# Layer-1 edge walk: summing the three bf16 parts of the node terms in PSUM and reading them there in the logits chain

A Trainium2 kernel in raw Bass, reviewed for correctness before it was run.

## The reference

~~~python
import numpy as np
import jax
import jax.numpy as jnp
def _softmax(x, axis=-1):
    return jax.nn.softmax(x, axis=axis)
def _gelu(x):
    return jax.nn.gelu(x, approximate=True)
def _silu(x):
    return jax.nn.silu(x)
def _sigmoid(x):
    return jax.nn.sigmoid(x)
def _layernorm(x, axis=-1, eps=1e-05):
    m = jnp.mean(x, axis=axis, keepdims=True)
    v = jnp.var(x, axis=axis, keepdims=True)
    return (x - m) / jnp.sqrt(v + eps)
def _scatter_add(tgt, idx, src, axis=0):
    return tgt.at[idx].add(src)
def _segment_sum(src, seg, n):
    return jax.ops.segment_sum(src, seg, n)
kernel_name = 'mk_gps_d1_gnn_r8_5834b6'
def setup_inputs(seed: int=0):
    np.random.seed(seed)
    _w = jnp.asarray
    def _rec_inputs():
        import jax
        import jax.numpy as jnp
        _gk = jax.random.key(seed)
        x = -0.0001074 + 0.9999 * jax.random.normal(jax.random.fold_in(_gk, 1), (6250, 256), jnp.float32)
        _s = jax.random.randint(jax.random.fold_in(_gk, 2), (50000,), 0, 6250, jnp.int32)
        _d = jax.random.randint(jax.random.fold_in(_gk, 3), (50000,), 0, 6250, jnp.int32)
        _loop = jnp.arange(6250, dtype=jnp.int32)
        src = jnp.concatenate([_s, _d, _loop])
        dst = jnp.concatenate([_d, _s, _loop])
        _o = jnp.argsort(dst, stable=True)
        src = src[_o]
        dst = dst[_o]
        return (x, src, dst)
    x, src, dst = _rec_inputs()
    def _L0_gnn_setup():
        import jax, jax.numpy as jnp
        import numpy as np
        N_ENT = 6250
        N_EDGE = 62500
        D = 256
        H1, C1 = (8, 64)
        NEG_SLOPE = 0.2
        LN_EPS = 1e-05
        def _gat_conv(x, edge_index, W, att_src, att_dst, bias, heads, out_ch, concat):
            n = x.shape[0]
            loops = jnp.arange(n)
            src = jnp.concatenate([edge_index[0], loops])
            dst = jnp.concatenate([edge_index[1], loops])
            h = (x @ W).reshape(n, heads, out_ch)
            a_src = jnp.sum(h * att_src[None], axis=-1)
            a_dst = jnp.sum(h * att_dst[None], axis=-1)
            e = jax.nn.leaky_relu(a_src[src] + a_dst[dst], NEG_SLOPE)
            m = jax.lax.stop_gradient(jax.ops.segment_max(e, dst, num_segments=n))
            p = jnp.exp(e - m[dst])
            denom = jax.ops.segment_sum(p, dst, num_segments=n)
            alpha = p / denom[dst]
            out = jax.ops.segment_sum(h[src] * alpha[..., None], dst, num_segments=n)
            out = out.reshape(n, heads * out_ch) if concat else out.mean(axis=1)
            return out + bias
        key = jax.random.key(seed)
        ks = jax.random.split(key, 12)
        s = 0.05
        return {'edge_index': jax.random.randint(ks[0], (2, N_EDGE), 0, N_ENT), 'x': jax.random.normal(ks[1], (N_ENT, D), dtype=jnp.float32), 'ln_w': jnp.ones((D,), jnp.float32), 'ln_b': jnp.zeros((D,), jnp.float32), 'W1': jax.random.normal(ks[2], (D, H1 * C1), dtype=jnp.float32) * s, 'att_src1': jax.random.normal(ks[3], (H1, C1), dtype=jnp.float32) * s, 'att_dst1': jax.random.normal(ks[4], (H1, C1), dtype=jnp.float32) * s, 'b1': jnp.zeros((H1 * C1,), jnp.float32), 'W2': jax.random.normal(ks[5], (H1 * C1, D), dtype=jnp.float32) * s, 'att_src2': jax.random.normal(ks[6], (1, D), dtype=jnp.float32) * s, 'att_dst2': jax.random.normal(ks[7], (1, D), dtype=jnp.float32) * s, 'b2': jnp.zeros((D,), jnp.float32)}
    _L0_gnn_all = _L0_gnn_setup()
    _L0_gnn_in = {k: v for k, v in _L0_gnn_all.items() if k in ('ln_w', 'ln_b', 'W1', 'att_src1', 'att_dst1', 'b1', 'W2', 'att_src2', 'att_dst2', 'b2')}
    del _L0_gnn_all
    def _L0_mix_setup():
        import jax, jax.numpy as jnp
        import numpy as np
        DIM = 256
        HEADS = 4
        DIM_HEAD = 32
        NUM_MEM = 4
        HIDDEN = HEADS * DIM_HEAD
        SCALE = DIM_HEAD ** (-0.5)
        def rmsnorm(x, g):
            n = jnp.linalg.norm(x, axis=-1, keepdims=True)
            return x / jnp.maximum(n, 1e-12) * g * x.shape[-1] ** 0.5
        key = jax.random.key(seed)
        ks = jax.random.split(key, 8)
        B, N = (4, 2048)
        return {'x': jax.random.normal(ks[0], (B, N, DIM), jnp.float32), 't': jax.random.normal(ks[1], (B,), jnp.float32), 'w_qkv': jax.random.normal(ks[2], (DIM, 3 * HIDDEN), jnp.float32) * 0.02, 'mem_kv': jax.random.normal(ks[3], (2, HEADS, DIM_HEAD, NUM_MEM), jnp.float32), 'w_out': jax.random.normal(ks[4], (HIDDEN, DIM), jnp.float32) * 0.02, 'b_out': jnp.zeros((DIM,), jnp.float32), 'g_out': jnp.ones((DIM,), jnp.float32), 'g_pre': jnp.ones((DIM,), jnp.float32)}
    _L0_mix_all = _L0_mix_setup()
    _L0_mix_in = {k: v for k, v in _L0_mix_all.items() if k in ('t', 'w_qkv', 'mem_kv', 'w_out', 'b_out', 'g_out', 'g_pre')}
    del _L0_mix_all
    def _L0_ffn_setup():
        import math
        import jax, jax.numpy as jnp
        import numpy as np
        CAPACITY_FACTOR = 1.25
        key = jax.random.key(seed)
        ks = jax.random.split(key, 5)
        B, L, D, F, E = (8, 1024, 256, 1024, 8)
        h = jax.random.normal(ks[0], (B, L, D), dtype=jnp.float32)
        gate_w = jax.random.normal(ks[1], (D, E), dtype=jnp.float32) * 0.02
        gate_b = jnp.zeros((E,), dtype=jnp.float32)
        w1 = jax.random.normal(ks[2], (E, D, F), dtype=jnp.float32) * (1.0 / math.sqrt(D))
        b1 = jnp.zeros((E, F), dtype=jnp.float32)
        w2 = jax.random.normal(ks[3], (E, F, D), dtype=jnp.float32) * (1.0 / math.sqrt(F))
        b2 = jnp.zeros((E, D), dtype=jnp.float32)
        return {'h': h, 'gate_w': gate_w, 'gate_b': gate_b, 'w1': w1, 'b1': b1, 'w2': w2, 'b2': b2}
    _L0_ffn_all = _L0_ffn_setup()
    _L0_ffn_in = {k: v for k, v in _L0_ffn_all.items() if k in ('gate_w', 'gate_b', 'w1', 'b1', 'w2', 'b2')}
    del _L0_ffn_all
    return {'x': x, 'src': src, 'dst': dst, 'L0_gnn_ln_w': _L0_gnn_in['ln_w'], 'L0_gnn_ln_b': _L0_gnn_in['ln_b'], 'L0_gnn_W1': _L0_gnn_in['W1'], 'L0_gnn_att_src1': _L0_gnn_in['att_src1'], 'L0_gnn_att_dst1': _L0_gnn_in['att_dst1'], 'L0_gnn_b1': _L0_gnn_in['b1'], 'L0_gnn_W2': _L0_gnn_in['W2'], 'L0_gnn_att_src2': _L0_gnn_in['att_src2'], 'L0_gnn_att_dst2': _L0_gnn_in['att_dst2'], 'L0_gnn_b2': _L0_gnn_in['b2'], 'L0_mix_t': _L0_mix_in['t'], 'L0_mix_w_qkv': _L0_mix_in['w_qkv'], 'L0_mix_mem_kv': _L0_mix_in['mem_kv'], 'L0_mix_w_out': _L0_mix_in['w_out'], 'L0_mix_b_out': _L0_mix_in['b_out'], 'L0_mix_g_out': _L0_mix_in['g_out'], 'L0_mix_g_pre': _L0_mix_in['g_pre'], 'L0_ffn_gate_w': _L0_ffn_in['gate_w'], 'L0_ffn_gate_b': _L0_ffn_in['gate_b'], 'L0_ffn_w1': _L0_ffn_in['w1'], 'L0_ffn_b1': _L0_ffn_in['b1'], 'L0_ffn_w2': _L0_ffn_in['w2'], 'L0_ffn_b2': _L0_ffn_in['b2']}
def reference(x, src, dst, L0_gnn_ln_w, L0_gnn_ln_b, L0_gnn_W1, L0_gnn_att_src1, L0_gnn_att_dst1, L0_gnn_b1, L0_gnn_W2, L0_gnn_att_src2, L0_gnn_att_dst2, L0_gnn_b2, L0_mix_t, L0_mix_w_qkv, L0_mix_mem_kv, L0_mix_w_out, L0_mix_b_out, L0_mix_g_out, L0_mix_g_pre, L0_ffn_gate_w, L0_ffn_gate_b, L0_ffn_w1, L0_ffn_b1, L0_ffn_w2, L0_ffn_b2):
    import jax
    import jax.numpy as jnp
    def _L0_gnn_ref(edge_index, x, ln_w, ln_b, W1, att_src1, att_dst1, b1, W2, att_src2, att_dst2, b2):
        import jax, jax.numpy as jnp
        import numpy as np
        N_ENT = 6250
        N_EDGE = 62500
        D = 256
        H1, C1 = (8, 64)
        NEG_SLOPE = 0.2
        LN_EPS = 1e-05
        def _gat_conv(x, edge_index, W, att_src, att_dst, bias, heads, out_ch, concat):
            n = x.shape[0]
            loops = jnp.arange(n)
            src = jnp.concatenate([edge_index[0], loops])
            dst = jnp.concatenate([edge_index[1], loops])
            h = (x @ W).reshape(n, heads, out_ch)
            a_src = jnp.sum(h * att_src[None], axis=-1)
            a_dst = jnp.sum(h * att_dst[None], axis=-1)
            e = jax.nn.leaky_relu(a_src[src] + a_dst[dst], NEG_SLOPE)
            m = jax.lax.stop_gradient(jax.ops.segment_max(e, dst, num_segments=n))
            p = jnp.exp(e - m[dst])
            denom = jax.ops.segment_sum(p, dst, num_segments=n)
            alpha = p / denom[dst]
            out = jax.ops.segment_sum(h[src] * alpha[..., None], dst, num_segments=n)
            out = out.reshape(n, heads * out_ch) if concat else out.mean(axis=1)
            return out + bias
        mu = jnp.mean(x, axis=-1, keepdims=True)
        var = jnp.var(x, axis=-1, keepdims=True)
        h = (x - mu) / jnp.sqrt(var + LN_EPS) * ln_w + ln_b
        h = jax.nn.elu(_gat_conv(h, edge_index, W1, att_src1, att_dst1, b1, H1, C1, True))
        return _gat_conv(h, edge_index, W2, att_src2, att_dst2, b2, 1, D, False)
    def _L0_mix_ref(x, t, w_qkv, mem_kv, w_out, b_out, g_out, g_pre):
        import jax, jax.numpy as jnp
        import numpy as np
        DIM = 256
        HEADS = 4
        DIM_HEAD = 32
        NUM_MEM = 4
        HIDDEN = HEADS * DIM_HEAD
        SCALE = DIM_HEAD ** (-0.5)
        def rmsnorm(x, g):
            n = jnp.linalg.norm(x, axis=-1, keepdims=True)
            return x / jnp.maximum(n, 1e-12) * g * x.shape[-1] ** 0.5
        b, n, c = x.shape
        xn = rmsnorm(x, g_pre)
        qkv = xn @ w_qkv
        q, k, v = jnp.split(qkv, 3, axis=-1)
        def to_heads(z):
            return z.reshape(b, n, HEADS, DIM_HEAD).transpose(0, 2, 3, 1)
        q, k, v = map(to_heads, (q, k, v))
        mk = jnp.broadcast_to(mem_kv[0], (b, HEADS, DIM_HEAD, NUM_MEM))
        mv = jnp.broadcast_to(mem_kv[1], (b, HEADS, DIM_HEAD, NUM_MEM))
        k = jnp.concatenate([mk, k], axis=-1)
        v = jnp.concatenate([mv, v], axis=-1)
        q = jax.nn.softmax(q, axis=-2) * SCALE
        k = jax.nn.softmax(k, axis=-1)
        context = jnp.einsum('bhdn,bhen->bhde', k, v)
        out = jnp.einsum('bhde,bhdn->bhen', context, q)
        out = out.transpose(0, 3, 1, 2).reshape(b, n, HIDDEN)
        out = rmsnorm(out @ w_out + b_out, g_out)
        return out + x
    def _L0_ffn_ref(h, gate_w, gate_b, w1, b1, w2, b2):
        import math
        import jax, jax.numpy as jnp
        import numpy as np
        CAPACITY_FACTOR = 1.25
        B, L, D = h.shape
        E = gate_w.shape[1]
        T = B * L
        C = max(1, math.ceil(CAPACITY_FACTOR * T / E))
        x = h.reshape(T, D)
        logits = x @ gate_w + gate_b
        probs = jax.nn.softmax(logits, axis=-1)
        idx = jnp.argmax(probs, axis=-1)
        prb = jnp.take_along_axis(probs, idx[:, None], axis=1)[:, 0]
        one_hot = jax.nn.one_hot(idx, E, dtype=jnp.float32)
        pos = (jnp.cumsum(one_hot, axis=0) * one_hot).sum(-1).astype(jnp.int32) - 1
        kept = pos < C
        pos_safe = jnp.where(kept, pos, C)
        buf = jnp.zeros((E, C, D), dtype=h.dtype).at[idx, pos_safe].set(x, mode='drop')
        hmid = jax.nn.relu(jnp.einsum('ecd,edf->ecf', buf, w1) + b1[:, None, :])
        ybuf = jnp.einsum('ecf,efd->ecd', hmid, w2) + b2[:, None, :]
        pos_g = jnp.minimum(pos, C - 1)
        y_tok = ybuf[idx, pos_g] * (prb * kept)[:, None]
        y = y_tok.reshape(B, L, D)
        y = jnp.nan_to_num(y, nan=0.0, posinf=10000.0, neginf=-10000.0)
        return y
    edge_index = jnp.stack([src, dst])
    xn = _layernorm(x, axis=-1)
    x = x + _L0_gnn_ref(edge_index, xn, L0_gnn_ln_w, L0_gnn_ln_b, L0_gnn_W1, L0_gnn_att_src1, L0_gnn_att_dst1, L0_gnn_b1, L0_gnn_W2, L0_gnn_att_src2, L0_gnn_att_dst2, L0_gnn_b2) + _L0_mix_ref(xn[None], L0_mix_t, L0_mix_w_qkv, L0_mix_mem_kv, L0_mix_w_out, L0_mix_b_out, L0_mix_g_out, L0_mix_g_pre)[0]
    x = x + _L0_ffn_ref(_layernorm(x, axis=-1)[None], L0_ffn_gate_w, L0_ffn_gate_b, L0_ffn_w1, L0_ffn_b1, L0_ffn_w2, L0_ffn_b2)[0]
    return x
_drawn_inputs = setup_inputs
def setup_inputs(seed=0):
    import zlib
    import numpy as np
    out = dict(_drawn_inputs(seed))
    spreads = {'L0_gnn_ln_w': (1.0, 0.6),
     'L0_gnn_ln_b': (0.0, 0.1),
     'L0_gnn_b1': (0.0, 0.1),
     'L0_gnn_b2': (0.0, 0.1),
     'L0_mix_b_out': (0.0, 0.1),
     'L0_mix_g_out': (1.0, 0.2),
     'L0_mix_g_pre': (1.0, 0.6),
     'L0_ffn_gate_b': (0.0, 0.1),
     'L0_ffn_b1': (0.0, 0.8),
     'L0_ffn_b2': (0.0, 0.8)}
    factors = {'L0_gnn_att_src1': 3.736,
     'L0_gnn_att_dst1': 8.0,
     'L0_gnn_att_src2': 8.0,
     'L0_gnn_att_dst2': 8.0,
     'L0_mix_w_qkv': 8.0,
     'L0_mix_mem_kv': 8.0,
     'L0_mix_w_out': 8.0}
    for name, (base, spread) in spreads.items():
        noise = np.random.default_rng([zlib.crc32(name.encode()), seed]).standard_normal(out[name].shape)
        drawn = base * np.exp(spread * noise) if base else spread * noise
        out[name] = jnp.asarray(drawn.astype(out[name].dtype))
    for name, factor in factors.items():
        out[name] = (out[name] * factor).astype(out[name].dtype)
    return out
~~~

## The kernel before

This version passed the check below.

Parts that the change does not touch are left out, as marked.

~~~python
from contextlib import ExitStack
import math
import concourse.bass as bass
from concourse import mybir
F32 = mybir.dt.float32
I32 = mybir.dt.int32
BF16 = mybir.dt.bfloat16
ALU = mybir.AluOpType
ACT = mybir.ActivationFunctionType
X = mybir.AxisListType.X
RMAX = bass.bass_isa.ReduceOp.max
IndexOn = bass.IndirectOffsetOnAxis
P = 128
N, D = 6250, 256
TILES = -(-N // P)
NP = TILES * P
LAST = N - (TILES - 1) * P
E = 106250
GROUP = 2 * P
GROUPS = -(-E // GROUP)
CROSS = TILES - 1
STEPS = GROUPS + CROSS
SLOTS = 2 * GROUPS + CROSS
KT = 4
PG = GROUPS // KT
VPB = CROSS // KT
PAIRED, ALONE = PG // 2, VPB // 4
BLOCK = PAIRED + ALONE
SEAT = PAIRED // 2
HALF_SLOTS, HALF_STEPS = 4 * SEAT + VPB, 2 * SEAT + VPB
# ... lines 31 to 33 left out
HALF = 4 * C1 + 4
ROW1 = 2 * HALF
ROW2 = D + 2
SLOPE = 0.2
EPS = 1e-5
SPREAD = 60.0
BIG = 2.0 ** 100
MH, MD, MEM = 4, 32, 4
QK = MH * MD
KCH = -(-N // 512)
EXPERTS, FF = 8, 1024
CAP = -(-5 * N // (4 * EXPERTS))
CT = -(-CAP // P)
ROWX = 2 * D + 4
AT_W, AT_ID, AT_R, AT_NM = 2 * D, 2 * D + 1, 2 * D + 2, 2 * D + 3
REC = ROWX - D
NOBODY = float(1 << 20)
# ... lines 51 to 130 left out
def gps_program(nc, x, src, dst, ln_w, ln_b, W1, att_s1, att_d1, b1, W2, att_s2, att_d2, b2,
# ... lines 132 to 134 left out
    with root:
        def dram(name, shape):
            return nc.dram_tensor(name, shape, F32).ap()
# ... lines 138 to 140 left out
        rows16 = nc.dram_tensor("rows16", [SLOTS, P], BF16).ap()
# ... lines 142 to 147 left out
        def allocator(stack):
            def sb(name, shape, dt=F32):
                return stack.enter_context(nc.sbuf_tensor(name, shape, dt))
            def sem(name):
                taken.append(nc.alloc_semaphore(name=name))
# ... lines 153 to 155 left out
        PS = root.enter_context(nc.psum_tensor("PS", [P, 8, 512], F32))
# ... lines 157 to 162 left out
        SRC = sb("SRC", [P, SLOTS + VPB], I32)
        DST = sb("DST", [P, SLOTS + VPB])
        TK = sb("TK", [1, STEPS], I32)
# ... lines 166 to 168 left out
        with ExitStack() as mid:
# ... lines 170 to 174 left out
            ADM = sb1("ADM1", [P, TILES, 2 * H1])
            SELF = sb1("SELF1", [P, TILES, H1])
            ACC = sb1("ACC1", [P, TILES, ROW1])
# ... lines 178 to 187 left out
        with ExitStack() as tokens:
            sbt, _ = allocator(tokens)
            XR = sbt("XR", [P, TILES, ROWX])
# ... lines 191 to 193 left out
            with ExitStack() as mid:
                sb2, _ = allocator(mid)
                ADM = sb2("ADM2", [P, TILES, 2])
                SELF = sb2("SELF2", [P, TILES, 1])
                ACC = sb2("ACC2", [P, TILES, D + 1])
# ... lines 199 to 202 left out
                XB = flat[:, 0:size].rearrange("p (u j n) -> p u j n", u=2, j=CT)
                XN = flat[:, size:size + 2 * CT * D].rearrange("p (u j n) -> p u j n", u=2, j=CT)
# ... lines 205 to 207 left out
PIECES = (4, 6, 11, 12, 16)
SCALAR_OWN, FIRST_OWN = 12, 3
def front(nc, allocator, dev, ACC):
# ... lines 211 to 214 left out
    FROM = [sum(PIECES[:p]) for p in range(len(PIECES) + 1)]
    whole = TILES - 1
    with ExitStack() as st:
        sb, sem = allocator(st)
        xt = ACC[:, :, :].rearrange("p t c -> p (t c)")[:, TILES * (ROW1 - D):].rearrange("p (t d) -> p t d", d=D)
        Y = sb("Y", [P, 4, D])
        YT = sb("YT", [P, 4, 2, P])
        WA = sb("WA", [P, 2, ROW1 + 16])
# ... lines 223 to 237 left out
        SE, DE = sb("SE", [PG, KT, GROUP], I32), sb("DE", [PG, KT, GROUP], I32)
        SF, DF = sb("SF", [PG, KT, GROUP]), sb("DF", [PG, KT, GROUP])
        D16, DV16 = sb("D16", [PG, KT, GROUP], BF16), sb("DV16", [CROSS, P], BF16)
        SEV, DEV = sb("SEV", [CROSS, P], I32), sb("DEV", [CROSS, P], I32)
        SFV, DFV = sb("SFV", [CROSS, P]), sb("DFV", [CROSS, P])
# ... lines 243 to 297 left out
        def _(pool):
# ... lines 299 to 304 left out
            pool.iota(iota_row[:, :], [[1, P]], base=0, channel_multiplier=0,
                      allow_small_or_imprecise_dtypes=True).then_inc(consts, 1)
            pool.iota(lane[:, :], [[0, 1]], base=0, channel_multiplier=1,
                      allow_small_or_imprecise_dtypes=True).then_inc(consts, 1)
            pool.iota(lanes[:, :], [[0, 1]], base=0, channel_multiplier=1,
                      allow_small_or_imprecise_dtypes=True).then_inc(consts, 1)
            pool.wait_ge(slots_ready, 1)
            for part, table in ((SEV, src), (DEV, dst)):
# ... lines 313 to 357 left out
        def _(pe):
# ... lines 359 to 390 left out
            for t in range(TILES):
# ... lines 392 to 397 left out
                if t == 6:
                    pe.wait_ge(tiles_ready, 1)
                    pe.matmul(PS[:, 6, :], ones[0:1, :], tile_f[:, 0:512], start=True, stop=True)
                    pe.matmul(PS[:, 7, 0:2 * GROUPS - 512], ones[0:1, :], tile_f[:, 512:], start=True, stop=True).then_inc(tiles_spread, 1)
                if t == 34:
                    pe.wait_ge(edges_float, 1)
# ... lines 404 to 412 left out
        def _(dve):
            own_, fold_, edge_ = Chain(dve, own), Chain(dve, fold_own), Chain(dve, edge_own)
            def statistics(p, some):
# ... lines 416 to 420 left out
                if some[-1] == b - 1:
                    own_.link(last)
            def spread(p):
                a, b = FROM[p], FROM[p + 1]
                me, mo, ve, vo = (bn[:, a:b, c] for c in (1, 4, 2, 5))
# ... lines 426 to 533 left out
            statistics(0, range(0, FROM[1]))
            spread(0)
            attention(0, lambda: scales(0))
            attention(1)
            statistics(1, range(FROM[1], FROM[2]))
            for t in range(TILES):
                rows(t)
                if t == 0:
                    spread(1)
                if t == 1:
                    scales(1)
# ... lines 545 to 549 left out
                if t in (4, 13, 23):
                    spread((4, 13, 23).index(t) + 2)
                if t in (6, 15, 25):
                    scales((6, 15, 25).index(t) + 2)
# ... lines 554 to 573 left out
            dve.tensor_reduce(extc[:, :], PS[0:2 * H1, 6, 0:P], X, ALU.max).then_inc(ext_most, 1)
def rounds(t, u, ring=2):
    return 16 * ((t - u) // ring) + 16 if isinstance(t, int) else (t - u) * (16 // ring) + 16
def rounds4(t, u):
    return (t - u) * 4 + 16
class Layer:
    def __init__(self, heads, row, wide, banks, logit_cols):
        self.heads = heads
        self.row = row
        self.wide = wide
        self.banks = banks
        self.logit_cols = logit_cols
LAYER1 = Layer(H1, ROW1, ROW1, 2, [256 + a * HALF + j for a in range(2) for j in range(4)])
LAYER2 = Layer(1, ROW2, D + 1, 1, [0])
def walk(nc, allocator, dev, layer, table, AD, ADM, SELF, ACC, arena=None):
    PS, ident, iota_row, ones, SRC, DST, TK = (dev[k] for k in (
        "PS", "ident", "iota_row", "ones", "SRC", "DST", "TK"))
    rows16, lanes = dev["rows16"], dev["lanes"]
    H, W = layer.heads, layer.wide
    tag = f"w{H}_"
    B = 4
    NB = SLOTS // B
    RING = 6
    CHUNK = 3
    assert SLOTS % B == 0
    with ExitStack() as st:
        sb, sem = allocator(st)
        place = sb if arena is None else carver(arena)
        G = place(tag + "G", [P, RING, B, layer.row])
        S = place(tag + "S", [P, RING, B, P])
        DR = sb(tag + "DR", [P, 2, CHUNK, B * P], BF16)
        ST = sb(tag + "ST", [P, 3, B, P], BF16)
        parts = sb(tag + "parts", [P, TILES, 3, 2 * H], BF16)
        node = sb(tag + "node", [P, 2, B, 2 * H])
        rest = sb(tag + "rest", [P, TILES, 2 * H])
        Z = sb(tag + "Z", [P, 2, B, H])
        PW = sb(tag + "PW", [P, RING, B, H])
        SW = None if H > 1 else place(tag + "SW", [P, 2, B, P])
        fetched = [sem(f"{tag}fetched{r}") for r in range(RING)]
        hot = sem(tag + "hot")
        row_in, st_ready = [sem(f"{tag}row_in{u}") for u in range(2)], sem(tag + "st_ready")
        spread = sem(tag + "spread")
        z_ready, weighed = sem(tag + "z_ready"), sem(tag + "weighed")
        scaled = sem(tag + "scaled")
        summed = sem(tag + "summed")
        merged = sem(tag + "merged")
        own = sem(tag + "logit_own")
        split, parts_ready = sem(tag + "split"), sem(tag + "parts_ready")
        act_scaled, raised = sem(tag + "act_scaled"), sem(tag + "raised")
        blank = None if H > 1 else place(tag + "blank", [P, ROWX])
        blank_ready, cleared = sem(tag + "blank_ready"), sem(tag + "cleared")
        exta = sb("x" + tag + "exta", [P, 2 * H])
        MX = sb("x" + tag + "MX", [P, TILES, H])
        XZ = sb("x" + tag + "Zb", [P, TILES, H])
        xspread = sb("x" + tag + "spread", [P, H])
        widest = sb("x" + tag + "widest", [P, 1])
        most, shift = sb("x" + tag + "most", [P, 1]), sb("x" + tag + "shift", [P, 1])
        shift_ready = sem("x" + tag + "shift_ready")
        wide = sb("x" + tag + "wide", [P, 1], I32)
        bound_own = sem("x" + tag + "bound_own")
        flag_ready, xz_ready = sem("x" + tag + "flag_ready"), sem("x" + tag + "self_logits")
        XG = place("x" + tag + "Gx", [P, layer.row])
        xidx = sb("x" + tag + "idx", [P, 1], I32)
        XS = place("x" + tag + "Sx", [P, P])
        off = sb("x" + tag + "off", [P, P])
        diag = S[:, 4:6, :, :].rearrange("p r b q -> p (r b) q")
        self_ready, own_scaled = sem(tag + "self_ready"), sem(tag + "own_scaled")
# ... lines 641 to 684 left out
        def _(act):
            def weigh(n, r):
                act.wait_ge(z_ready, n + 1)
                if H == 8:
                    act.activation(weights_of(r), Z[:, r % 2, :, :], ACT.Exp).then_inc(raised, 1)
# ... lines 690 to 707 left out
            with act.If(act.value_load(wide[0:1, 0:1], min_val=0, max_val=1) > 0):
                act.activation(xidx[:, :], SRC[:, 0:1], ACT.Copy).then_inc(xstaged, 1)
                for s, _ in tiles(act, 1, SLOTS, 1):
                    act.wait_ge(xfetched, 16 * s)
                    act.activation(xidx[:, :], SRC[:, bass.ds(s, 1)], ACT.Copy).then_inc(xstaged, 1)
            act.wait_ge(xz_ready, 1)
            act.activation(SELF[:, :, :], XZ[:, :, :], ACT.Exp).then_inc(self_ready, 1)
            act.wait_ge(self_ready, 1)
            act.activation(ACC[:, :, :].rearrange("p t (a c) -> p (t a) c", a=2)[:, :, 4 * C1:],
                           SELF[:, :, :].rearrange("p t (a h) -> p (t a) h", a=2), ACT.Copy).then_inc(own_scaled, 1)
            scale_own(TILES - 1)
            weigh(0, 0)
            scale_own(TILES - 2)
            scale_own(TILES - 3)
            weigh(1, 1)
            scale_last(0, 0)
            for t in range(TILES - SCALAR_OWN, TILES - 3):
                scale_own(t)
            def step(n, r):
                scale_last(n + 1, (r + 1) % RING)
                weigh(n + 2, (r + 2) % RING)
            for b in places(act, 0, NB - RING, RING):
                n, r = b.n, b.slot(RING)
                step(n, r)
            for n in range(NB - RING, NB - 3):
                step(n, n % RING)
            scale_last(NB - 2, (NB - 2) % RING)
            weigh(NB - 1, (NB - 1) % RING)
            scale_last(NB - 1, (NB - 1) % RING)
        @block.tensor
        def _(pe):
            def spread_nodes(n):
                r, steps, t = n % RING, steps_of(n), tiles_of(mybir.EngineType.PE, n)
                if n < 3:
                    pe.wait_ge(st_ready, n + 1)
                if n > 1:
                    pe.wait_ge(scaled, 2 * n - 2)
                for (_, j, slots), at in zip(steps, t):
                    for b in slots:
                        last = pe.matmul(PS[:, 6 + r % 2, b * 6 * H:(b + 1) * 6 * H], ST[:, r % 3, b, :],
                                         parts[:, bass.ds(at, 1), :, :].rearrange("p a i b -> p (a i b)"), start=True, stop=True)
                last.then_inc(spread, 1)
            def sum_up(n, r, at, k, _, slots):
                if n < 3 or n >= NB - 3:
                    pe.wait_ge(scaled, 2 * n + slots[0] // 2 + 1)
                if H == 8 and B - 1 in slots:
                    pe.wait_ge(act_scaled, n + 1)
                if k > 2 and not (0 in slots and n < NB - 3 and paired(n - 2, n)):
                    pe.wait_ge(merged, k - 1)
                for b in slots:
                    for a in range(layer.banks):
                        if H == 8:
                            lhsT, rhs = S[:, r, b, :], G[:, r, b, a * HALF:(a + 1) * HALF]
                        else:
                            lhsT, rhs = SW[:, r % 2, b, :], G[:, r, b, 1:1 + W]
                        last = pe.matmul(PS[:, 2 * at + a, 0:W // layer.banks], lhsT, rhs, start=b == slots[0], stop=b == slots[-1])
                last.then_inc(summed, 1)
            def step(n):
                for at, step_ in zip(seats_of(n, 3), steps_of(n)):
                    sum_up(n, n % RING, at, *step_)
                if n < NB - 3:
                    spread_nodes(n + 3)
            pe.wait_ge(flag_ready, 1)
            with pe.If(pe.value_load(wide[0:1, 0:1], min_val=0, max_val=1) > 0):
                for s, _ in tiles(pe, 0, SLOTS, 1):
                    pe.wait_ge(cols, s + 1)
                    for h in range(H):
                        o = PS[:, h // 4, (h % 4) * P:(h % 4 + 1) * P]
                        pe.matmul(o, ones[:, :], diag[:, h, :], start=True, stop=False)
                        last = pe.matmul(o, off[:, :], ident[:, :], start=False, stop=True)
                    last.then_inc(spread_out, 1)
            pe.wait_ge(parts_ready, 1)
            for n in range(3):
                spread_nodes(n)
            for n in range(NB):
                step(n)
        @block.vector
        def _(dve):
            def one_hot(n, half):
                two = slice(2 * half, 2 * half + 2)
                last = dve.tensor_tensor(S[:, n % RING, two, :], one(iota_row[:, :], 1, 2), one(DST[:, n * B + 2 * half:n * B + 2 * half + 2], 2, P), ALU.is_equal)
                if half:
                    last.then_inc(hot, 1)
            def turned_hot(n):
                u, v = divmod(n % (2 * CHUNK), CHUNK)
                if v == 0:
                    dve.wait_ge(row_in[u], n // (2 * CHUNK) * 16 + 16)
                dve.tensor_scalar(ST[:, n % 3, :, :].rearrange("p b e -> p (b e)"), DR[:, u, v, :], lanes[:, 0:1], None, ALU.is_equal).then_inc(st_ready, 1)
            def logits(n, between=lambda b: None):
                r = n % RING
                dve.wait_ge(spread, n + 1)
                dve.tensor_reduce(node[:, r % 2, :, :], PS[:, 6 + r % 2, 0:B * 6 * H].rearrange("p (b i c) -> p b c i", b=B, i=3), X, ALU.add).then_inc(own, 1)
                dve.wait_ge(fetched[r], filled(n // RING))
                between(0)
                dve.wait_ge(own, 3 * n + 1)
                a_src = G[:, r, :, :].rearrange("p b (a c) -> p b a c", a=2)[:, :, :, 4 * C1:]
                a_dst = node[:, r % 2, :, 0:H].rearrange("p b (a c) -> p b a c", a=2)
                z4 = Z[:, r % 2, :, :].rearrange("p b (a c) -> p b a c", a=2)
                z = Z[:, r % 2, :, :]
                dve.tensor_tensor(z4, a_src, a_dst, ALU.add).then_inc(own, 1)
                between(1)
                dve.wait_ge(own, 3 * n + 2)
                dve.scalar_tensor_tensor(z, z, SLOPE, z, ALU.mult, ALU.max).then_inc(own, 1)
                between(2)
                dve.wait_ge(own, 3 * n + 3)
                dve.scalar_tensor_tensor(z, z, shift[:, 0:1], node[:, r % 2, :, H:2 * H], ALU.subtract, ALU.subtract).then_inc(z_ready, 1)
                between(3)
            def scale(n, b):
                r = n % RING
                if b == 0:
                    dve.wait_ge(raised, n + 1)
                if b == 1:
                    dve.wait_ge(weighed, n + 1)
                row = G[:, r, b, :].rearrange("p (a c) -> p a c", a=2)
                feat = row[:, :, 0:4 * C1].rearrange("p a (h c) -> p a h c", h=4)
                weight = weights_of(r)[:, b, :].rearrange("p (a c) -> p a c", a=2)
                last = dve.tensor_tensor(feat, feat, one(weight, 3, C1), ALU.mult)
                if b > 0:
                    last.then_inc(scaled, 1)
            def merge(t, at, k, _, slots):
                dve.wait_ge(summed, k + 1)
                acc = ACC[:, bass.ds(t, 1), :].rearrange("p t (a c) -> p (t a) c", a=2)
                dve.tensor_tensor(acc, acc, PS[:, 2 * at:2 * at + 2, 0:HALF], ALU.add).then_inc(merged, 1)
            def scale_own(a, b):
                for t in range(a, b):
                    feat = ACC[:, t, :].rearrange("p (a c) -> p a c", a=2)[:, :, 0:4 * C1].rearrange("p a (h c) -> p a h c", h=4)
                    weight = SELF[:, t, :].rearrange("p (a h) -> p a h", a=2)
                    dve.tensor_tensor(feat, feat, one(weight, 3, C1), ALU.mult).then_inc(own_scaled, 1)
            left = []
            def step(n, hots=True, more=True):
                mine = list(zip(tiles_of(mybir.EngineType.DVE, n), seats_of(n, 3), steps_of(n)))
                scale(n + 1, 0)
                scale(n + 1, 1)
                if left:
                    dve.wait_ge(merged, mine[0][2][0])
                for t, at, step_ in left:
                    merge(t, at, *step_)
                scale(n + 1, 2)
                def earlier():
# ... lines 847 to 865 left out
            bound_.link(dve.tensor_reduce(most[:, :], exta[:, 0:H], X, ALU.max))
            dve.tensor_scalar(shift[:, :], most[:, :], 0.0, None, ALU.max).then_inc(shift_ready, 1)
            dve.tensor_scalar(wide[:, :], widest[:, :], SPREAD, None, ALU.is_gt).then_inc(flag_ready, 1)
            dve.sem_inc(merged, 1)
# ... lines 870 to 875 left out
            with dve.If(dve.value_load(wide[0:1, 0:1], min_val=0, max_val=1) > 0):
# ... lines 877 to 881 left out
                def largest(k, slots):
                    t = dve.value_load(TK[0:1, bass.ds(k, 1)], min_val=0, max_val=TILES - 1)
                    xown_.at(1 + slots[0] * per)
                    for s in slots:
                        dve.wait_ge(xfetched, 16 * s + 16)
                        xown_.link(dve.tensor_scalar(XS[:, :], iota_row[:, :], DST[:, bass.ds(s, 1)], None, ALU.is_equal))
                        xown_.link(dve.tensor_scalar(off[:, :], XS[:, :], 1.0, BIG, ALU.subtract, ALU.mult))
                        for h, c in enumerate(layer.logit_cols):
# ... lines 890 to 914 left out
            dve.wait_ge(bound_own, 9)
            dve.tensor_tensor(XZ[:, :, :], MX[:, :, :], ADM[:, :, H:2 * H], ALU.subtract).then_inc(xz_ready, 1)
            dve.wait_ge(shift_ready, 1)
            split_.link(dve.tensor_scalar(ADM[:, :, H:2 * H], ADM[:, :, H:2 * H], shift[:, 0:1], None, ALU.subtract))
# ... lines 919 to 921 left out
            split_.link(dve.tensor_tensor(rest[:, :, :], rest[:, :, :], parts[:, :, 1, :], ALU.subtract))
            dve.tensor_copy(parts[:, :, 2, :], rest[:, :, :]).then_inc(parts_ready, 1)
            for n in range(3):
                turned_hot(n)
# ... lines 926 to 939 left out
MIX = {"prepare": (2, 0, 1, 3), "keys": (5, TILES, 1, 5), "context": (59, 2 * (TILES // 4), 1, 5), "fold": (88, 0, 1, 5),
# ... lines 941 to 954 left out
def walk2(nc, allocator, dev, table, AD, ADM, SELF, ACC, XR, rings):
# ... lines 956 to 959 left out
    W = D + 1
    B = 4
    NB = SLOTS // B
    RING = 6
    CHUNK = 3
    PAIRS = MIX["context"][1] + 1
    SUMS = (0, 2, 4, 5)
    assert SLOTS % B == 0
    with ExitStack() as st:
        sb, sem = allocator(st)
        place = carver(rings)
        G = place("w1_G", [P, RING, B, ROW2])
        SW = place("w1_SW", [P, 2, B, P])
        DR = sb("w1_DR", [P, 2, CHUNK, B * P], BF16)
        HS = place("w1_HS", [P, 2, ROW2])
        ST = sb("w1_ST", [P, 3, B, P], BF16)
# ... lines 976 to 979 left out
        Z = sb("w1_Z", [P, 2, B, 1])
        PW = sb("w1_PW", [P, RING, B, 1])
# ... lines 982 to 989 left out
        MX, XZ = sb("xw1_MX", [P, TILES, 1]), sb("xw1_Zb", [P, TILES, 1])
# ... lines 991 to 994 left out
        XG = early("xw1_Gx", [P, ROW2])
# ... lines 996 to 999 left out
        HALFWAY = TILES - 20
        blank = early("blank", [P, REC])
        XA = early("XA", [P, 6, D])
        YA = early("YA", [P, 2, D])
        YTA = early("YTA", [P, 2, 2, P])
        KE = early("KE", [P, N + MEM])
        V = early("V", [P, TILES, QK])
        KX = early("KX", [P, 2, 2 * P])
        EK = early("EK", [P, 2, 2, P])
        WR = early("WR", [P, 2, 3 * QK])
        WKV = early("WKV", [P, 2, 2 * QK])
        WO = early("WO", [P, D])
# ... lines 1012 to 1016 left out
        YC = after_mine[:, 0:D]
        YT = after_mine[:, D:2 * D].rearrange("p (k q) -> p k q", k=2)
        WQ = sb("WQ", [P, 2, QK])
        QT = sb("QT", [P, P])
# ... lines 1021 to 1129 left out
        def _(act):
            def weigh(n, r):
                act.wait_ge(z_ready, n + 1)
                act.activation(PW[:, r, :, :], Z[:, r % 2, :, :], ACT.Exp).then_inc(weighed, 1)
            def keys(a):
# ... lines 1135 to 1149 left out
                def keep(t):
                    if t.among(TILES):
                        rows = LAST if t.fixed and t.base == TILES - 1 else P
                        act.wait_ge(a_kv, t.n + 1)
                        act.activation(KE[:, bass.ds(t.n * P, rows)], PS[:, 3, QK:QK + rows], ACT.Copy)
                        act.activation(V[0:rows, bass.ds(t.n, 1), :].rearrange("p a b -> p (a b)"), PS[0:rows, 3, 0:QK], ACT.Copy).then_inc(a_copied, 1)
                copy(a.back(2))
                keep(a.back(4))
                normal(a)
            def context(a):
                def exps(g):
                    if g.among(PAIRS):
# ... lines 1162 to 1167 left out
                        act.activation(KX[:, g.slot(2), 0:w], KE[:, bass.ds(g.n * 2 * P, w)], ACT.Exp, bias=nkm[:, :],
                                       accum_out=kg[:, bass.ds(g.n, 1)]).then_inc(b_exp, 1)
                def copy(g):
                    if g.among(PAIRS):
# ... lines 1172 to 1178 left out
            def queries(a, phase):
# ... lines 1180 to 1213 left out
                def root(t):
                    if t.base % 6 == 0 and t.among(TILES):
                        w = min(6, TILES - t.base) if t.fixed else 6
                        act.wait_ge(c_ot, t.n + w)
                        act.sem_inc(act_passed, 1)
                        act.activation(ss[:, bass.ds(t.n, w)], ss[:, bass.ds(t.n, w)], ACT.Sqrt).then_inc(c_root, 1)
                if phase == 0:
                    normal(a)
# ... lines 1222 to 1232 left out
            with act.If(act.value_load(wide[0:1, 0:1], min_val=0, max_val=1) > 0):
                act.activation(xidx[:, :], SRC[:, 0:1], ACT.Copy).then_inc(xstaged, 1)
                for s, _ in tiles(act, 1, SLOTS, 1):
                    act.wait_ge(xfetched, 16 * s)
                    act.activation(xidx[:, :], SRC[:, bass.ds(s, 1)], ACT.Copy).then_inc(xstaged, 1)
            act.wait_ge(xz_ready, 1)
            act.activation(SELF[:, :, :], XZ[:, :, :], ACT.Exp).then_inc(self_ready, 1)
# ... lines 1240 to 1256 left out
        def _(pe):
            def spread_nodes(b_, t=None):
# ... lines 1259 to 1261 left out
                if not isinstance(n, int) or n > 1:
                    pe.wait_ge(z_ready, n - 1)
                for (_, j, slots), at in zip(steps_of(b_), t):
                    for b in slots:
                        last = pe.matmul(PS[:, 6 + r % 2, b * 6:(b + 1) * 6], ST[:, r % 3, b, :],
                                         parts[:, bass.ds(at, 1), :, :].rearrange("p a i b -> p (a i b)"), start=True, stop=True)
                last.then_inc(spread, 1)
            def sum_up(n, r, at, k, _, slots):
                pe.wait_ge(scaled, 2 * n + slots[0] // 2 + 1)
# ... lines 1271 to 1337 left out
            def fold(m):
# ... lines 1339 to 1341 left out
                if m == 3:
                    pe.wait_ge(k_ctx, 2)
                    pe.matmul(PS[:, 3, 0:D], ctxT[:, :], WO[:, :], start=True, stop=True).then_inc(k_done, 1)
            def queries(a, phase):
                def turn_q(t):
# ... lines 1347 to 1362 left out
                def product_o(t):
                    if t.among(TILES):
                        pe.wait_ge(c_qt, t.n + 1)
                        pe.wait_ge(c_exp, min(t.n + 3, TILES) if t.fixed else t.n + 3)
                        if not t.fixed or t.base > 0:
                            pe.wait_ge(c_ot, t.n)
                        pe.matmul(PS[:, 3, 2 * P:2 * P + D], QT[:, :], CW[:, :], start=True, stop=True).then_inc(c_o, 1)
                def product_q(t):
                    if t.among(TILES):
# ... lines 1372 to 1388 left out
            pe.wait_ge(ext_most, 1)
            pe.matmul(PS[:, 7, 0:2], extc[:, 0:1].to_broadcast([2, P]), ident[0:2, 0:2], start=True, stop=True).then_inc(ext_all, 1)
            pe.wait_ge(flag_ready, 1)
            with pe.If(pe.value_load(wide[0:1, 0:1], min_val=0, max_val=1) > 0):
                for s, _ in tiles(pe, 0, SLOTS, 1):
                    pe.wait_ge(cols, s + 1)
                    pe.matmul(PS[:, 0, 0:P], ones[:, :], diag[:, :], start=True, stop=False)
                    pe.matmul(PS[:, 0, 0:P], off[:, :], ident[:, :], start=False, stop=True).then_inc(spread_out, 1)
            pe.wait_ge(parts_ready, 1)
            for n in range(3):
# ... lines 1399 to 1410 left out
        def _(dve):
            mix_ = Chain(dve, mix_own)
            def turned_hot(b_):
                u, v = divmod(b_.slot(2 * CHUNK), CHUNK)
                dve.wait_ge(row_in[u], b_.round(2 * CHUNK) * 16 + 16)
                if not b_.fixed or b_.base > 2:
                    dve.wait_ge(spread, b_.n - 2)
                dve.tensor_scalar(ST[:, b_.slot(3), :, :].rearrange("p b e -> p (b e)"), DR[:, u, v, :], lanes[:, 0:1], None, ALU.is_equal).then_inc(st_ready, 1)
            def logits(n, r, rounds, between=lambda b: None):
                dve.wait_ge(spread, n + 1)
                dve.wait_ge(fetched[r], rounds * (16 * B) + 16 * B)
                z = Z[:, r % 2, :, :]
                dve.tensor_reduce(node[:, r % 2, :, :], PS[:, 6 + r % 2, 0:B * 6].rearrange("p (b i c) -> p b c i", b=B, i=3), X, ALU.add).then_inc(own, 1)
                between(0)
                dve.wait_ge(own, 4 * n + 1)
                dve.tensor_tensor(z, G[:, r, :, 0:1], node[:, r % 2, :, 0:1], ALU.add).then_inc(own, 1)
                between(1)
                dve.wait_ge(own, 4 * n + 2)
                dve.scalar_tensor_tensor(z, z, SLOPE, z, ALU.mult, ALU.max).then_inc(own, 1)
                between(2)
                dve.wait_ge(own, 4 * n + 3)
                dve.tensor_tensor(z, z, node[:, r % 2, :, 1:2], ALU.subtract).then_inc(own, 1)
                dve.wait_ge(own, 4 * n + 4)
                dve.tensor_scalar(z, z, 1.0, None, ALU.min).then_inc(z_ready, 1)
                between(3)
            def scale(n, r, j):
# ... lines 1437 to 1441 left out
            def merge(at, k, _, slots):
# ... lines 1443 to 1446 left out
                dve.tensor_tensor(acc, acc, PS[:, SUMS[at], 0:W], ALU.add).then_inc(merged, 1)
            def step(b, more=True):
                n, r = b.n, b.slot(RING)
                scale(n + 1, (r + 1) % RING, 0)
# ... lines 1451 to 1487 left out
            def keys(a, b):
                add_mine(a.back(2), b)
                t = a.back(5)
                if t.among(TILES):
# ... lines 1492 to 1494 left out
                    if t.fixed and t.base == TILES - 1:
                        mix_.link(last)
                        dve.tensor_reduce(nkm[:, :], kmx[:, :], X, ALU.max, negate=True).then_inc(keys_max, 1)
            def fold(m):
                if m == 0:
# ... lines 1500 to 1510 left out
            def queries(a, phase):
                def largest(t):
                    if t.among(TILES):
                        dve.wait_ge(c_q, t.n + 1)
                        dve.tensor_reduce(nqm[:, t.slot(2), :], PS[:, 3, 0:QK].rearrange("p (h d) -> p h d", h=MH), X, ALU.max,
                                          negate=True).then_inc(c_max, 1)
                def share(t):
                    if t.among(TILES):
# ... lines 1519 to 1549 left out
            dve.tensor_reduce(ext[:, 0:1], by_head, X, ALU.max)
            dve.tensor_reduce(ext[:, 1:2], by_head, X, ALU.min, negate=True).then_inc(ext_ready, 1)
            dve.sem_inc(merged, 1)
            dve.memset(blank[:, 0:AT_ID - D], 0.0).then_inc(blank_ready, 1)
# ... lines 1554 to 1597 left out
            bound_.link(dve.scalar_tensor_tensor(XZ[:, :, :], XZ[:, :, :], SLOPE, XZ[:, :, :], ALU.mult, ALU.max))
            dve.tensor_tensor(XZ[:, :, :], XZ[:, :, :], ADM[:, :, 1:2], ALU.subtract).then_inc(xz_ready, 1)
            split_ = Chain(dve, split)
            split_.link(dve.tensor_copy(parts[:, :, 0, :], ADM[:, :, :]))
            split_.link(dve.tensor_tensor(rest[:, :, :], ADM[:, :, :], parts[:, :, 0, :], ALU.subtract))
            split_.link(dve.tensor_copy(parts[:, :, 1, :], rest[:, :, :]))
            split_.link(dve.tensor_tensor(rest[:, :, :], rest[:, :, :], parts[:, :, 1, :], ALU.subtract))
            dve.tensor_copy(parts[:, :, 2, :], rest[:, :, :]).then_inc(parts_ready, 1)
            dve.wait_ge(zeroed, 1 + -(-(TILES - HALFWAY) // 4))
            logits(0, 0, 0, lambda c: turned_hot(At(None, RING, 3)) if c == 0 else None)
# ... lines 1608 to 1626 left out
def between(nc, allocator, dev, ACC, AD2):
    PS, ident, table1, table2 = (dev[k] for k in ("PS", "ident", "table1", "table2"))
    W2A, b1c, b1m = (dev[k] for k in ("W2A", "b1c", "b1m"))
    FT = F1 // P
    FIRST = [0] + list(range(1, TILES + 1, 4))
    GR = len(FIRST) - 1
    BANKS = 6
    assert FIRST[-1] == TILES
    with ExitStack() as st:
        sb, sem = allocator(st)
        RD = sb("RD", [P, TILES, H1])
        EX = sb("EX", [P, 4, 4 * P])
        ELT = sb("ELT", [P, 2, FT, 4 * P])
# ... lines 1640 to 1769 left out
PARTS = (4, 5, 8, 14, 10, 8)
AHEAD, LEAD, ROOT = 3, 3, 2
def deliver(nc, allocator, dev, ACC, XR, weights_in, XB, first_in):
    PS, ident, ones, iota_row, xbuf, out = (dev[k] for k in ("PS", "ident", "ones", "iota_row", "xbuf", "out"))
    AT = [sum(PARTS[:g]) for g in range(len(PARTS) + 1)]
    LASTG = len(PARTS) - 1
    NOWHERE = float(1 << 20)
    assert AT[-1] == TILES
    with ExitStack() as st:
        sb, sem = allocator(st)
        RD = dev["rstd"]
# ... lines 1781 to 1786 left out
        XT = sb("XT1", [P, 4, 2, P])
        lmax, first, psum_, place, full = (sb(n, [P, TILES]) for n in ("lmax", "first", "psum_", "place", "full"))
        spare = carver(dev["SRC"][:, :].bitcast(F32))
        EXL, CU = spare("EXL", [P, TILES, EXPERTS]), spare("CU", [P, TILES, EXPERTS])
        LG = dev["DST"][:, 6 * TILES:(6 + EXPERTS) * TILES].rearrange("p (t e) -> p t e", e=EXPERTS)
        OH = sb("OH", [P, TILES, EXPERTS], BF16)
        BASE = sb("BASE", [P, len(PARTS), EXPERTS], BF16)
        MORE = sb("MORE", [P, EXPERTS])
# ... lines 1795 to 1815 left out
        def _(pool):
            pool.memset(ones16[:, :], 1.0).then_inc(consts, 1)
            pool.affine_select(out=tri[:, :], in_=ones[:, :], compare_op=ALU.is_gt, fill=0.0,
                               base=0, pattern=[[1, P]], channel_multiplier=-1).then_inc(consts, 1)
            pool.iota(lane[:, :], [[0, 1]], base=0, channel_multiplier=1, allow_small_or_imprecise_dtypes=True).then_inc(consts, 1)
            pool.iota(order[:, :], [[-1, EXPERTS]], base=EXPERTS, channel_multiplier=0, allow_small_or_imprecise_dtypes=True).then_inc(consts, 1)
            pool.iota(XR[:, :, AT_ID], [[P, TILES]], base=0, channel_multiplier=1, allow_small_or_imprecise_dtypes=True).then_inc(record, 1)
            pool.wait_ge(record, 1)
            for g in range(len(PARTS)):
# ... lines 1825 to 1831 left out
        def _(dve):
# ... lines 1833 to 1841 left out
            def sums(a, b):
                for t in range(a, b):
# ... lines 1844 to 1848 left out
                    if t + 1 in AT:
                        own_.link(last)
                        spread(AT.index(t + 1) - 1)
            def spread(g):
                s, w = slice(AT[g], AT[g + 1]), PARTS[g]
                if g == 0:
# ... lines 1855 to 1865 left out
            def choose(g):
# ... lines 1867 to 1881 left out
                own_.link(dve.tensor_tensor(CU[:, s, :], LG[:, s, :], each(lmax[:, s]), ALU.is_equal))
                dve.tensor_tensor(EXL[:, s, :], LG[:, s, :], each(lmax[:, s]), ALU.subtract).then_inc(shifted, 1)
                own_.link(dve.tensor_tensor(CU[:, s, :], CU[:, s, :], all_(order[:, :]), ALU.mult))
                own_.link(dve.tensor_reduce(first[:, s], CU[:, s, :], X, ALU.max))
# ... lines 1886 to 1980 left out
def experts(nc, allocator, dev, weights_in, XB, XN, first_in):
    PS, ident, xbuf, out = (dev[k] for k in ("PS", "ident", "xbuf", "out"))
    w1, w2, c1, c2 = (dev[k] for k in ("w1", "w2", "c1", "c2"))
    KF = FF // P
    CH = [(0, 512), (512, CAP - 512)]
    REST = CAP - (CT - 1) * P
    with ExitStack() as st:
        sb, sem = allocator(st)
        XT = sb("XT", [P, 2, CT * P])
        HT = sb("HT", [P, KF, CAP])
        who = sb("who", [P, 2, CT], I32)
        Y = sb("Ye", [P, 4, D])
        CW = sb("CWe", [P, 4, D])
        CL = sb("CL", [P, 2, D])
        YX = sb("YX", [P, 2, D])
        number = sb("numb", [P, 2, D], I32)
        finite = sb("fini", [P, 2, D], I32)
        O = sb("Oe", [P, 4, D])
# ... lines 1999 to 2006 left out
        PER = 4
# ... lines 2008 to 2012 left out
        def _(sp):
            def load_rows(e, u):
                sp.dma_start(XB[:, u, :, :], xbuf[bass.ds(e * CAP, CT * P), :].rearrange("(j p) n -> p j n", p=P)).then_inc(rows_in[u], 16)
            load_rows(1, 1)
            with nc.allow_non_contiguous_dma(reason="a bias per partition"):
# ... lines 2018 to 2070 left out
        def _(act):
            def norm(u, j):
                act.activation(XN[:, u, j, :], XB[:, u, j, 0:D], ACT.Identity, bias=XB[:, u, j, AT_NM - D:AT_NM - D + 1],
                               scale=XB[:, u, j, AT_R - D:AT_R - D + 1]).then_inc(normed, 1)
            def expert(e, u, more=True):
                act.wait_ge(weights_in[u], (e - u) * 32 + 64)
                if isinstance(e, int) and e == 0:
# ... lines 2078 to 2166 left out
INS = ["x", "src", "dst", "L0_gnn_ln_w", "L0_gnn_ln_b", "L0_gnn_W1", "L0_gnn_att_src1", "L0_gnn_att_dst1",
# ... lines 2168 to 2180 left out
def kernel(**inputs):
# ... lines 2182 to 2186 left out
    args = [nc.dram_tensor(n, a.shape, mybir.dt.from_np(a.dtype), kind="ExternalInput").ap() for n, a in arrays.items()]
    out = nc.dram_tensor("out", [N, D], F32, kind="ExternalOutput").ap()
# ... lines 2189 to 2192 left out
~~~

## The change

The destination terms are kept as three bf16 parts that sum to the fp32 value. The change lets the tensor engine add the parts by running three accumulating matmuls into the same 16 columns per slot. The vector engine then reads the finished terms straight from PSUM, so the `tensor_reduce` and the `node` buffer go away. The logits chain drops to three dependent operations, and independent vector work fills the time before the spread result is needed.

~~~diff
--- before.py
+++ after.py
@@ -603,9 +603,8 @@
         S = place(tag + "S", [P, RING, B, P])
         DR = sb(tag + "DR", [P, 2, CHUNK, B * P], BF16)
         ST = sb(tag + "ST", [P, 3, B, P], BF16)
         parts = sb(tag + "parts", [P, TILES, 3, 2 * H], BF16)
-        node = sb(tag + "node", [P, 2, B, 2 * H])
         rest = sb(tag + "rest", [P, TILES, 2 * H])
         Z = sb(tag + "Z", [P, 2, B, H])
         PW = sb(tag + "PW", [P, RING, B, H])
         SW = None if H > 1 else place(tag + "SW", [P, 2, B, P])
@@ -743,10 +742,11 @@
                 if n > 1:
                     pe.wait_ge(scaled, 2 * n - 2)
                 for (_, j, slots), at in zip(steps, t):
                     for b in slots:
-                        last = pe.matmul(PS[:, 6 + r % 2, b * 6 * H:(b + 1) * 6 * H], ST[:, r % 3, b, :],
-                                         parts[:, bass.ds(at, 1), :, :].rearrange("p a i b -> p (a i b)"), start=True, stop=True)
+                        for i in range(3):
+                            last = pe.matmul(PS[:, 6 + r % 2, b * 2 * H:(b + 1) * 2 * H], ST[:, r % 3, b, :],
+                                             parts[:, bass.ds(at, 1), i, :].rearrange("p a b -> p (a b)"), start=i == 0, stop=i == 2)
                 last.then_inc(spread, 1)
             def sum_up(n, r, at, k, _, slots):
                 if n < 3 or n >= NB - 3:
                     pe.wait_ge(scaled, 2 * n + slots[0] // 2 + 1)
@@ -794,24 +794,23 @@
                     dve.wait_ge(row_in[u], n // (2 * CHUNK) * 16 + 16)
                 dve.tensor_scalar(ST[:, n % 3, :, :].rearrange("p b e -> p (b e)"), DR[:, u, v, :], lanes[:, 0:1], None, ALU.is_equal).then_inc(st_ready, 1)
             def logits(n, between=lambda b: None):
                 r = n % RING
-                dve.wait_ge(spread, n + 1)
-                dve.tensor_reduce(node[:, r % 2, :, :], PS[:, 6 + r % 2, 0:B * 6 * H].rearrange("p (b i c) -> p b c i", b=B, i=3), X, ALU.add).then_inc(own, 1)
+                node = PS[:, 6 + r % 2, 0:B * 2 * H].rearrange("p (b c) -> p b c", b=B)
                 dve.wait_ge(fetched[r], filled(n // RING))
                 between(0)
-                dve.wait_ge(own, 3 * n + 1)
+                dve.wait_ge(spread, n + 1)
                 a_src = G[:, r, :, :].rearrange("p b (a c) -> p b a c", a=2)[:, :, :, 4 * C1:]
-                a_dst = node[:, r % 2, :, 0:H].rearrange("p b (a c) -> p b a c", a=2)
+                a_dst = node[:, :, 0:H].rearrange("p b (a c) -> p b a c", a=2)
                 z4 = Z[:, r % 2, :, :].rearrange("p b (a c) -> p b a c", a=2)
                 z = Z[:, r % 2, :, :]
                 dve.tensor_tensor(z4, a_src, a_dst, ALU.add).then_inc(own, 1)
                 between(1)
-                dve.wait_ge(own, 3 * n + 2)
+                dve.wait_ge(own, 2 * n + 1)
                 dve.scalar_tensor_tensor(z, z, SLOPE, z, ALU.mult, ALU.max).then_inc(own, 1)
                 between(2)
-                dve.wait_ge(own, 3 * n + 3)
-                dve.scalar_tensor_tensor(z, z, shift[:, 0:1], node[:, r % 2, :, H:2 * H], ALU.subtract, ALU.subtract).then_inc(z_ready, 1)
+                dve.wait_ge(own, 2 * n + 2)
+                dve.scalar_tensor_tensor(z, z, shift[:, 0:1], node[:, :, H:2 * H], ALU.subtract, ALU.subtract).then_inc(z_ready, 1)
                 between(3)
             def scale(n, b):
                 r = n % RING
                 if b == 0:
~~~

## The check

The check is the build for the chip, then a run in the instruction-level simulator with its race detector on. The run must end, and the outputs must be finite and agree with the reference within bounds. The ways it can end:

A. it passes
B. a data race: two accesses to the same memory (SBUF, PSUM or DRAM) that nothing orders, a PSUM bank conflict among them
C. a semaphore race: a wait that different increments can meet, or an increment or clear that is not ordered with a wait and can change what the wait sees
D. deadlock or hang: instructions wait on each other for ever, whether the build finds the cycle, the simulator stops, or the run times out
E. NaN or inf turns up in an output or on the way
F. wrong values: finite, but they differ from the reference by more than the check allows
G. a read of memory that was never written or still holds another tile's data, or an access out of bounds
H. the build refuses the kernel: no space, an operand or instruction that the hardware rules do not allow, or a check of the builder such as low-precision accumulation
I. the chip stops the program with an error

## The review, before the run

**PSUM accumulation, safe.** For each `b` the three matmuls run back to back with `start=i == 0, stop=i == 2`. A start clears the written bits of the whole bank on the written quadrants (the Trainium skill, "PSUM — Partial Sum Buffer"). Slot `b` is finished before slot `b+1` starts, so no open group loses its bits. The columns are `b*16` to `(b+1)*16`, so 64 of 512 are used, and the reader takes `0:B * 2 * H`. The one-hot products are exact and the sums are fp32.

**Reuse of banks 6 and 7, safe.** DVE now reads the node terms in the bank until the last `scalar_tensor_tensor` of `logits(n)`. PE rewrites it in `spread_nodes(n+2)` after `wait_ge(scaled, 2 * (n+2) - 2)`, which is 2n+2. `scale` increments `scaled` for b=1 and b=2, so this value means `scale(n, 2)` has finished. That follows the `z_ready` operation in DVE order, and again through `weighed`. `sum_up` uses banks 0 to 5 only.

**Counts of `own`, safe.** There are now two increments per batch, and the waits are 2n+1 and 2n+2. The third operation increments `z_ready`. One engine makes all these increments and waits.

**Operands.** Each vector instruction has one PSUM tensor input. `a_dst` is [P,4,2,4] and matches `z4`. `parts[:, bass.ds(at, 1), i, :]` has a size-1 dimension of step 48 folded over a run of 16. This is harmless if the builder ignores the step of a size-1 dimension, and a small build risk otherwise.

**`Z`, `shift`, `G`.** `Z` reuse is still ordered by the `weighed` wait in `scale`. `shift` and `fetched` are still waited on. No wait was added that could close a cycle.

**The moved `spread` wait, least trusted.** Before, `dve.wait_ge(spread, n + 1)` opened `logits(n)`, so everything in `between(0)` came after the matmuls of `spread_nodes(n)`. Now `between(0)` runs first, after only the `fetched` wait.

The work that could depend on this is `turned_hot`. It writes `ST[:, n % 3, :, :]`, and `spread_nodes` reads that ring of three. In this walk `turned_hot` waits only on `row_in`. Nothing inside it protects the slot from PE's earlier read. The sibling in `walk2` has exactly that guard: `dve.wait_ge(spread, b_.n - 2)`. Here the order must come from the caller.

Three slots are filled before the loop (`for n in range(3): turned_hot(n)`). The natural pairing is therefore `turned_hot(n+3)` inside `logits(n)`. `walk2` shows this pairing at c == 0: `logits(0, 0, 0, lambda c: turned_hot(At(None, RING, 3)) if c == 0 else None)`.

With that pairing here, `turned_hot(3)` writes slot 0 before DVE has waited for `spread` >= 1. PE may still be reading slot 0 in `spread_nodes(0)`. `fetched` is a DMA count, and the one that `logits(0)` waits for says nothing about PE. `st_ready` and `row_in` order only the other direction.

In steady state `step(m)` calls `logits(m+2)`. The previous batch's remaining merge proves `sum_up(m-1)`, but PE issues `spread_nodes(m+2)` after that. The slot of `turned_hot(m+5)` is therefore not covered, unless a merge of batch m comes first. A race detector would report this even if the timing happened to work.

What could save the change is the hidden callback doing `turned_hot` at c >= 1, or pairing it as n+2. In the n+2 case the previous `logits` wait suffices. The visible evidence favours n+3 at c == 0.

If `one_hot` ran in `between(0)`, it would raise a similar question for `S`, but the earlier merge waits on `summed` would probably cover it.

Chances: A 36, B 50, C 1, D 2, E 1, F 2, G 1, H 6, I 1.

Forecast: B

## The result

The version failed with a data race.

~~~text
RaceCondition: Single-core race (core 0)
WRITE(w8_ST) without proper synchronization with prior op WRITE(w8_ST) which is DVE instruction #296, but this WRITE is only synchronized with DVE instructions through #294.
Prior Instruction I-23711 : DVE TensorScalarPtr wait:S[w8_row_in0]>=16 out=[dt.bfloat16@w8_ST_set:[[1536, 128], [1, 512]]] in=[dt.bfloat16@w8_DR_set:[[3072, 128], [1, 512]], dt.float32@lanes_set:[[1, 128], [1, 1]]] op0=AluOpType.is_equal reverse0=False op1=AluOpType.bypass reverse1=False apply_transpose=False is_tensor_scalar_addr=False is_scalar_tensor_tensor=False is_tensor_tensor_scan=False negate_second_output=False  update:S[w8_st_ready]++1
Current Instruction I-23720 : DVE TensorScalarPtr wait:S[w8_row_in1]>=16 out=[dt.bfloat16@w8_ST_set:[[1536, 128], [1, 512]]] in=[dt.bfloat16@w8_DR_set+1536:[[3072, 128], [1, 512]], dt.float32@lanes_set:[[1, 128], [1, 1]]] op0=AluOpType.is_equal reverse0=False op1=AluOpType.bypass reverse1=False apply_transpose=False is_tensor_scalar_addr=False is_scalar_tensor_tensor=False is_tensor_tensor_scan=False negate_second_output=False  update:S[w8_st_ready]++1
~~~

## The repair

A later version passed the same check. Against the failing version:

~~~diff
--- before.py
+++ after.py
@@ -790,21 +790,21 @@
                     last.then_inc(hot, 1)
             def turned_hot(n):
                 u, v = divmod(n % (2 * CHUNK), CHUNK)
                 if v == 0:
                     dve.wait_ge(row_in[u], n // (2 * CHUNK) * 16 + 16)
                 dve.tensor_scalar(ST[:, n % 3, :, :].rearrange("p b e -> p (b e)"), DR[:, u, v, :], lanes[:, 0:1], None, ALU.is_equal).then_inc(st_ready, 1)
             def logits(n, between=lambda b: None):
                 r = n % RING
                 node = PS[:, 6 + r % 2, 0:B * 2 * H].rearrange("p (b c) -> p b c", b=B)
+                dve.wait_ge(spread, n + 1)
+                between(0)
                 dve.wait_ge(fetched[r], filled(n // RING))
-                between(0)
-                dve.wait_ge(spread, n + 1)
                 a_src = G[:, r, :, :].rearrange("p b (a c) -> p b a c", a=2)[:, :, :, 4 * C1:]
                 a_dst = node[:, :, 0:H].rearrange("p b (a c) -> p b a c", a=2)
                 z4 = Z[:, r % 2, :, :].rearrange("p b (a c) -> p b a c", a=2)
                 z = Z[:, r % 2, :, :]
                 dve.tensor_tensor(z4, a_src, a_dst, ALU.add).then_inc(own, 1)
                 between(1)
                 dve.wait_ge(own, 2 * n + 1)
                 dve.scalar_tensor_tensor(z, z, SLOPE, z, ALU.mult, ALU.max).then_inc(own, 1)
                 between(2)
~~~

## Why

The fault is the place of the `spread` wait in `logits`. Before the change, `dve.wait_ge(spread, n + 1)` was the first instruction of `logits(n)`, followed by the `tensor_reduce`, the `fetched` wait and `between(0)`. The change deleted the reduce and put the wait after `between(0)`, just before the new first reader of the PSUM bank. That is early enough for the bank but too late for the callback.

The two instructions in the message can be counted out. `turned_hot(n)` splits `n % 6` by `CHUNK` = 3 into `u` and `v`, and waits on `row_in` only when `v` is 0.

- The prior instruction waits `w8_row_in0` for 16 and reads `w8_DR` from offset 0. That is n = 0, and it writes `ST` slot 0.
- The current instruction waits `w8_row_in1` for 16 and reads `w8_DR` at +1536, which is 3 × 512. That is n = 3, and `3 % 3` is again slot 0.

The order that kept these two writes apart was indirect:

1. `turned_hot(0)` increments `st_ready`.
2. `spread_nodes(0)` on PE waits `st_ready` >= 1 and reads slot 0.
3. Its last matmul increments `spread`.
4. DVE waits `spread` >= 1.
5. `turned_hot(3)` overwrites slot 0.

The change moved step 4 behind step 5. What remained in front of `turned_hot(3)` inside `logits(0)` were the `fetched` and `row_in` waits. Neither orders it behind the slot's earlier use.

The detector reported the pair of DVE writes: instruction #296 is the prior write, and the current one is synchronized only through #294. The same missing wait also leaves PE's read of slot 0 in `spread_nodes(0)` unordered against the overwrite. That follows from the code; the message does not name it.

The caller that passes `turned_hot(3)` is left out above. The repair shows where the call sits: it moves only two waits around `between(0)`, and the check then passes. The call is therefore in callback 0 of `logits(0)`. At callback 1 or later the failing version would already have waited on `spread`. Before `logits(0)`, the repair would not have reached it.

The repair puts `dve.wait_ge(spread, n + 1)` in front of `between(0)`. This is a cure. The increment hangs on the last matmul that reads `ST` slot `n % 3`, so a `turned_hot(n + 3)` called in that callback, as `turned_hot(3)` is, comes after both the old write and its reader.

The `dve.wait_ge(fetched[r], filled(n // RING))` line also moves, to below `between(0)`. It still stands ahead of the `tensor_tensor` that reads `G`, and has nothing to do with the fault. Moving the `spread` line alone to the top should serve as well (not run).

The repair keeps the three accumulating matmuls, the PSUM reads, the removal of `node` and the `own` counts of 2n+1 and 2n+2. The repaired version passed with them, so none of them is the fault.

Two things are not settled. What instruction #294 is remains open; it would fit the last linked step of the `split_` chain just before the final copy into `parts`, but no listing confirms it. Whether later trips also lacked an order is open too, because the message names one pair.

## On a chip

It could do harm, though the reported pair is not the likely way: both writes are on DVE, whose queue the Trainium skill ("TensorE: Matmul & The Clock Gate") calls strict FIFO, with other vector work between them. The danger is PE still reading `ST` slot 0 for batch 0 while DVE writes batch 3's one-hot there, since engines run in parallel unless a semaphore stands between them; the node terms would then be wrong with no error. This rests on the code and the skill; nothing shown tells whether the gather wait would hide it by timing.

## The review in hindsight

The review named both the cause and the letter. The deciding step was to ask what else the moved wait had protected besides the PSUM bank: "everything in `between(0)` came after the matmuls of `spread_nodes(n)`." It then took the ring of three in `ST`, noticed that `turned_hot` here lacks the guard its `walk2` sibling has (`dve.wait_ge(spread, b_.n - 2)`), and used the prologue of three fills plus the visible `walk2` call to infer `turned_hot(n+3)` at callback 0. The message's n = 0 and n = 3 on slot 0 are exactly that pair.

One thing it left out: it described the conflict, rightly, as DVE's write against PE's read, and did not mention the two DVE writes. The detector reported DVE's write against its own earlier write. The chain from `st_ready` through PE to `spread` was the order for both, and following it from its first link would have shown that a detector which does not count one engine's program order as synchronization could name the two writes first.

## What to carry to other kernels

When a semaphore wait is moved later because its obvious consumer moved, list everything between the old and the new place, callbacks included, and ask which of it relied on the wait. A wait for a reader's completion often also guards reuse of that reader's input ring, and carries the order between two writes of one slot by the same engine. Where a sibling routine has an explicit guard that this one lacks, find the wait that stands in for it before moving anything.
